# A change to a kernel

A Trainium2 kernel in Tile for eight cores. Each change is traced through the code before it is run; then its result is given, and at the end why.

## The inputs

From the reference program:

~~~python
kernel_name = 'mk_decoder_preln_d1_seqx_r4_23ee3c'
~~~

The reference program's inputs, by name, type and shape, before any split over the cores:

~~~text
x: bfloat16 [4, 512, 512]
ctx_512: bfloat16 [4, 512, 128]
L0_attn_weight_qkv: bfloat16 [3072, 512]
L0_attn_weight_proj: bfloat16 [512, 2048]
L0_ffn_gate_w: bfloat16 [8, 512]
L0_ffn_w1: bfloat16 [8, 352, 512]
L0_ffn_w2: bfloat16 [8, 352, 512]
L0_ffn_w3: bfloat16 [8, 512, 352]
L0_ffn_sw1: bfloat16 [704, 512]
L0_ffn_sw2: bfloat16 [704, 512]
L0_ffn_sw3: bfloat16 [512, 704]
~~~

## The kernel

This version passes the check below.

~~~python
from contextlib import ExitStack
from itertools import islice
import numpy as np
import concourse.bass as bass
from concourse import mybir
from concourse.libnrt import PhysicalAddress, get_dma_mask_from_physical, logical_to_physical_core_id
F32 = mybir.dt.float32
BF = mybir.dt.bfloat16
I32 = mybir.dt.int32
ALU = mybir.AluOpType
ACT = mybir.ActivationFunctionType
AX = mybir.AxisListType
POOL = mybir.EngineType.Pool
GROUPS = [list(range(8))]
EPS = 1e-5
SC = 1.0 / float(np.sqrt(128.0))
XSC = 0.25
MAGIC = 0x5F1FFFF9
SEED_C, SEED_D = 0.703952253, 2.38924456
NB = 11
NS = 6
REC_LO, REC_HI = float(np.exp(-60.0)), float(np.exp(40.0))
def input_shard_spec():
    b = ("core_a", "core_b")
    return {
        "x": (b, None, None),
        "ctx_512": (b, None, None),
        "L0_attn_weight_qkv": ("hbm", None),
        "L0_attn_weight_proj": (None, "hbm"),
        "L0_ffn_w1": ("hbm", None, None),
        "L0_ffn_w2": ("hbm", None, None),
        "L0_ffn_w3": ("hbm", None, None),
    }
def phys_of_rank(arm, r):
    first = arm.logical - arm.logical % 8
    return logical_to_physical_core_id(first + r, arm.node_id_4, trn_type="TRN2")
def engines_between(a, b):
    mask = get_dma_mask_from_physical(a, b)
    return [e for e in range(16) if mask >> e & 1]
def transfer(sem, dst_phys, engines, src, dst):
    pa = PhysicalAddress.from_phys(dst_phys)
    return bass.RemoteDMATransfer(
        dma_engine_mask=sum(1 << e for e in engines),
        srcs=[src],
        dsts=[bass.Dst(dst, rid=pa.rid, pnc=pa.pnc, write_sem=sem.sem)],
        alu_op=bass.HOSTGEN_ALU_COPY,
    )
def merge(*streams, until=None):
    live = [[start, k, gen, rate] for k, (gen, start, rate) in enumerate(streams)]
    while live:
        live.sort(key=lambda e: (e[0], e[1]))
        cost = next(live[0][2], None)
        if cost is None:
            if live.pop(0)[2] is until:
                return
        else:
            live[0][0] += cost * live[0][3]
def kernel(tc, ins, outs):
    nc = tc.nc
    x_d, ctx_d = ins["x"], ins["ctx_512"]
    wqkv_d, wp_d = ins["L0_attn_weight_qkv"], ins["L0_attn_weight_proj"]
    gate_d = ins["L0_ffn_gate_w"]
    w1_d, w2_d, w3_d = ins["L0_ffn_w1"], ins["L0_ffn_w2"], ins["L0_ffn_w3"]
    sw1_d, sw2_d, sw3_d = ins["L0_ffn_sw1"], ins["L0_ffn_sw2"], ins["L0_ffn_sw3"]
    out = outs[0]
    pid = nc.partition_id()
    half = pid % 2
    comb_own = [nc.dram_tensor("comb_own%d" % i, (8, 128), BF).ap() for i in range(2)]
    comb_peer = [nc.dram_tensor("comb_peer%d" % i, (8, 128), BF).ap() for i in range(2)]
    es = ExitStack()
    with es:
        big = es.enter_context(tc.tile_pool(name="big", bufs=1))
        wk = es.enter_context(tc.tile_pool(name="wk", bufs=3))
        sml = es.enter_context(tc.tile_pool(name="sml", bufs=2))
        ps = es.enter_context(tc.psum_pool(name="ps", bufs=1))
        def sc_tile():
            return ps.tile([128, 2, 512], F32, name="sc", tag="sc", bufs=2)
        def mm(shape, dt=F32):
            return ps.tile(shape, dt, name="mm", tag="mm", bufs=3)
        def acc_tile():
            return ps.tile([128, 512], F32, name="acc", tag="acc", bufs=1)
        flip = [0]
        def evict(o, i, eng=None):
            if eng is None:
                flip[0] ^= 1
                eng = "v" if flip[0] else "s"
            if eng == "v":
                nc.vector.tensor_copy(o, i)
            else:
                nc.scalar.copy(o, i)
        nc.scalar.preload_act_table_set("natural_log_exp_and_others")
        xb = big.tile([128, 4, 512], BF, name="xb")
        x_v = x_d[0, :, :].rearrange("(b p) c -> p b c", p=128)
        wqT = big.tile([128, 6144], BF, name="wqT", tag="wqT")[:].rearrange("p (k r) -> p k r", k=4)
        pT = big.tile([128, 8, 512], BF, name="pT", tag="pT")
        cn = big.tile([128, 4, 128], BF, name="cn")
        gn = big.tile([8, 512], BF, name="gn")
        w1T = big.tile([128, 4, NB * 128], BF, name="w1T")
        w2T = big.tile([128, 4, NB * 128], BF, name="w2T")
        s1T = big.tile([128, 4, NS * 128], BF, name="s1T")
        s2T = big.tile([128, 4, NS * 128], BF, name="s2T")
        w3n = big.tile([128, 4, 1408], BF, name="w3n")
        s3n = big.tile([128, 4, 768], BF, name="s3n")
        s3T = big.tile([128, NS, 512], BF, name="s3T")
        nc.sync.dma_start(out=xb[:, 0:2, :], in_=x_v[:, 0:2, :])
        for k in range(2):
            rows = slice(k * 768, (k + 1) * 768)
            nc.sync.dma_start_transpose(out=wqT[:, :, rows], in_=wqkv_d[rows, :])
            if k == 0:
                nc.sync.dma_start(out=xb[:, 2:4, :], in_=x_v[:, 2:4, :])
        nc.sync.dma_start_transpose(out=pT[:], in_=wp_d[:, :])
        nc.sync.dma_start(out=cn[:], in_=ctx_d[0, :, :].rearrange("(b p) c -> p b c", p=128))
        nc.sync.dma_start(out=gn[:], in_=gate_d[:, :])
        for t, d in ((s1T, sw1_d), (s2T, sw2_d)):
            nc.gpsimd.memset(t[:, :, 704:768], 0.0)
            nc.sync.dma_start_transpose(out=t[:, :, 0:704], in_=d[:, :])
        for t, d in ((w1T, w1_d), (w2T, w2_d)):
            nc.sync.dma_start_transpose(out=t[:], in_=d[:, :, :].flatten_outer_dims())
        nc.gpsimd.memset(s3n[:, :, 704:768], 0.0)
        nc.sync.dma_start(out=s3n[:, :, 0:704], in_=sw3_d[:, :].rearrange("(b p) i -> p b i", p=128))
        for cb in range(4):
            nc.sync.dma_start(
                out=w3n[:, cb, :].rearrange("p (e i) -> p e i", e=4),
                in_=w3_d[:, cb * 128:(cb + 1) * 128, :].rearrange("e p i -> p e i"),
            )
        ident = big.tile([128, 128], BF, name="ident")
        nc.gpsimd.memset(ident[:], 0.0)
        nc.gpsimd.affine_select(
            out=ident[:], in_=ident[:], compare_op=ALU.not_equal, fill=1.0,
            base=0, pattern=[[-1, 128]], channel_multiplier=1,
        )
        ones = big.tile([128, 128], BF, name="ones")
        nc.gpsimd.memset(ones[:], 1.0)
        keep = big.tile([128, 128], BF, name="keep")
        nc.gpsimd.memset(keep[:], 1.0)
        nc.gpsimd.affine_select(
            out=keep[:], in_=keep[:], compare_op=ALU.is_ge, fill=0.0,
            base=0, pattern=[[1, 128]], channel_multiplier=-1,
        )
        maskq = big.tile([128, 128], BF, name="maskq")
        nc.gpsimd.memset(maskq[:], 0.0)
        nc.gpsimd.affine_select(
            out=maskq[:], in_=maskq[:], compare_op=ALU.is_ge, fill=-1e30,
            base=0, pattern=[[-1, 128]], channel_multiplier=1,
        )
        gmask = big.tile([128, 8], F32, name="gmask")
        nc.gpsimd.memset(gmask[:], 1.0)
        nc.gpsimd.affine_select(
            out=gmask[:], in_=gmask[:], compare_op=ALU.is_ge, fill=0.0,
            base=0, pattern=[[-16, 8]], channel_multiplier=1,
        )
        nc.gpsimd.affine_select(
            out=gmask[:], in_=gmask[:], compare_op=ALU.is_ge, fill=0.0,
            base=15, pattern=[[16, 8]], channel_multiplier=-1,
        )
        epst = big.tile([128, 1], F32, name="epst")
        nc.vector.memset(epst[:], EPS)
        def ln_scale_act(src, tag):
            st = sml.tile([128, 6], F32, name="sta" + tag)
            mv = sml.tile([128, 1, 2], F32, name="mva" + tag)
            y = sml.tile([128, 1], F32, name="ya" + tag)
            nc.vector.bn_stats(st[:], src)
            nc.vector.bn_aggr(mv[:, 0, :], st[:])
            nc.scalar.activation(y[:], mv[:, 0, 1:2], ACT.Ln, bias=epst[:])
            nc.scalar.activation(y[:], y[:], ACT.Exp, scale=-0.5)
            return mv, y
        def ln_scale(src, tag):
            st = sml.tile([128, 6], F32, name="st" + tag)
            mv = sml.tile([128, 1, 2], F32, name="mv" + tag)
            ve = sml.tile([128, 1], F32, name="ve" + tag)
            y = sml.tile([128, 1], F32, name="y" + tag)
            a = sml.tile([128, 1], F32, name="a" + tag)
            nc.vector.bn_stats(st[:], src)
            nc.vector.bn_aggr(mv[:, 0, :], st[:])
            v = nc.vector
            v.tensor_scalar(ve[:], mv[:, 0, 1:2], EPS, None, ALU.add)
            v.tensor_scalar(y[:].bitcast(I32), ve[:].bitcast(I32), 1, None, ALU.logical_shift_right)
            v.tensor_scalar(y[:].bitcast(I32), y[:].bitcast(I32), -1.0, float(MAGIC), ALU.mult, ALU.add)
            for c1, c0 in ((-SEED_C, SEED_C * SEED_D), (-0.5, 1.5)):
                v.scalar_tensor_tensor(a[:], y[:], ve[:], y[:], ALU.mult, ALU.mult)
                v.tensor_scalar(a[:], a[:], c1, c0, ALU.mult, ALU.add)
                v.tensor_tensor(y[:], y[:], a[:], ALU.mult)
            return mv, y
        def bad_flag(rec, n):
            ok = sml.tile([128, n], F32, name="ok%d" % n)
            cnt = sml.tile([128, 1], F32, name="cnt")
            cb16 = sml.tile([128, 1], BF, name="cb16")
            nc.vector.tensor_scalar(ok[:], rec, REC_LO, None, ALU.is_ge)
            nc.vector.scalar_tensor_tensor(ok[:], rec, REC_HI, ok[:], ALU.is_le, ALU.mult)
            nc.vector.tensor_reduce(cnt[:], ok[:], AX.X, ALU.min)
            nc.vector.tensor_copy(cb16[:], cnt[:])
            return cb16, n
        def misc(wide):
            return sc_tile()[:, 0, :] if wide else mm([128, 512])[:]
        def add_flag(cb16_n, wide=False):
            cb16, n = cb16_n
            fl = sml.tile([128, 1], I32, name="fl")
            count = misc(wide)[:, 0:1]
            nc.tensor.matmul(count, ones[:], cb16[:], start=True, stop=True)
            nc.vector.tensor_scalar(fl[:], count, 127.5, None, ALU.is_lt)
            tc.mark_branch_hint_location("redo%d" % n, "LikelyTaken")
            return fl, n
        def when_bad(fl_n):
            fl, n = fl_n
            flag = nc.values_load(fl[0:1, 0:1], min_val=0, max_val=1)
            return tc.If(flag, preferred_fallthrough_block=True, label="redo%d" % n)
        def row_softmax(s, n, scale):
            mx = wk.tile([128, 1], F32, name="mx", bufs=2)
            p = wk.tile([128, 512], BF, name="pr", bufs=1)
            nc.vector.reduce_max(mx[:], s, axis=AX.X)
            nc.vector.tensor_scalar(mx[:], mx[:], -scale, None, ALU.mult)
            nc.scalar.activation(p[:, 0:n], s, ACT.Exp, scale=scale, bias=mx[:])
            return p
        def to_keys(p, n):
            pt = mm([128, 4, 128], BF)
            o = wk.tile([128, 4, 128], BF, name="pts", bufs=1)
            for j in range(n):
                nc.tensor.transpose(pt[:, j, :], p[:, j * 128:(j + 1) * 128], ident[:])
            nc.vector.tensor_copy(o[:, 0:n, :], pt[:, 0:n, :])
            return o
        def transpose4(src, dst, eng, wide=False):
            t = misc(wide).bitcast(BF)[:, 0:512].rearrange("p (k t) -> p k t", k=4)
            for k in range(4):
                nc.tensor.transpose(t[:, k, :], src[:, k * 128:(k + 1) * 128], ident[:])
            evict(dst, t, eng)
        xn = [big.tile([128, 2, 512], BF, name="xn%d" % h, tag="xn") for h in range(2)]
        xnT = [big.tile([128, 4, 256], BF, name="xnT%d" % h) for h in range(2)]
        qT = [big.tile([128, 2, 8, 128], BF, name="qT%d" % h) for h in range(2)]
        kT = [big.tile([128, 2, 256], BF, name="kT%d" % h) for h in range(2)]
        va = [big.tile([128, 2, 2, 129], BF, name="va%d" % h) for h in range(2)]
        oT = [big.tile([128, 8, 128], BF, name="oT%d" % i, tag="oT%d" % (i % 2)) for i in range(4)]
        pb = [big.tile([128, 2, 512], BF, name="pb%d" % h) for h in range(2)]
        x2 = [big.tile([128, 512], F32, name="x2_%d" % h) for h in range(2)]
        x3 = [big.tile([128, 512], F32, name="x3_%d" % h) for h in range(2)]
        recv1 = [big.tile([128, 512], BF, name="recv1_%d" % h) for h in range(2)]
        rec = [big.tile([128, n], F32, name="rec%d" % n) for n in (16, 48, 32)]
        def norm1(h):
            for u in range(2):
                i = 2 * h + u
                mv, y = ln_scale_act(xb[:, i, :], "1%d" % u)
                nc.vector.tensor_scalar(
                    xn[h][:, u, :], xb[:, i, :], mv[:, 0, 0:1], y[:], ALU.subtract, ALU.mult
                )
        def norm1_T(h, eng):
            for u in range(2):
                transpose4(xn[h][:, u, :], xnT[h][:, :, u * 128:(u + 1) * 128], eng)
        wqTv = wqT.rearrange("p k (g r) -> p k g r", g=2)
        def qkv(h, engs):
            ne = [0]
            def ev(o, i):
                evict(o, i, engs[ne[0] % len(engs)])
                ne[0] += 1
            nc.gpsimd.memset(va[h][:, :, :, 128:129], 1.0)
            for g in range(2):
                t = mm([128, 2, 256])
                for k in range(4):
                    r0 = g * 768 + 512
                    nc.tensor.matmul(
                        t[:, 0, :], wqT[:, k, r0:r0 + 128], xnT[h][:, k, :], start=(k == 0), stop=(k == 3)
                    )
                ev(kT[h][:, g, :], t[:, 0, :])
                yield 0.53
                for a in range(2):
                    t = mm([128, 2, 256])
                    for u in range(2):
                        r0 = g * 768 + (2 * a + u) * 128
                        for k in range(4):
                            nc.tensor.matmul(
                                t[:, u, :], wqT[:, k, r0:r0 + 128], xnT[h][:, k, :], start=(k == 0), stop=(k == 3)
                            )
                    hd = g * 4 + 2 * a
                    ev(
                        qT[h][:, :, hd:hd + 2, :].rearrange("p b u t -> p u b t"),
                        t[:].rearrange("p u (b t) -> p u b t", b=2),
                    )
                    yield 1.05
            t = mm([128, 2, 2, 128])
            for u in range(2):
                for k in range(4):
                    nc.tensor.matmul(
                        t[:, u, :, :], xnT[h][:, k, u * 128:(u + 1) * 128], wqTv[:, k, :, 640:768],
                        start=(k == 0), stop=(k == 3),
                    )
            ev(va[h][:, :, :, 0:128], t[:])
            yield 1.05
        def attn_scores(i, g):
            p = wk.tile([128, 4, 4, 128], BF, name="p", bufs=3)
            for j0 in range(0, i + 1, 2):
                n = min(2, i + 1 - j0)
                s = sc_tile()
                for u in range(n):
                    j = j0 + u
                    nc.tensor.matmul(
                        s[:, u, :], kT[j // 2][:, g, (j % 2) * 128:(j % 2 + 1) * 128],
                        qT[i // 2][:, i % 2, 4 * g:4 * g + 4, :].rearrange("p r t -> p (r t)"),
                        start=True, stop=True,
                    )
                nc.scalar.activation(
                    p[:, j0:j0 + n, :, :].rearrange("p j r t -> p j (r t)"), s[:, 0:n, :], ACT.Exp, scale=SC
                )
            nc.vector.tensor_tensor(
                p[:, i, :, :], p[:, i, :, :], keep[:].unsqueeze(1).to_broadcast([128, 4, 128]), ALU.mult
            )
            return p
        def rec1_of(i):
            return rec[i // 2][:, (i % 2) * 8:(i % 2 + 1) * 8]
        def attn_values(i, g, p):
            on = wk.tile([128, 4, 128], BF, name="on")
            rc = rec1_of(i)
            for a in range(2):
                o = mm([128, 2, 129])
                for u in range(2):
                    for j in range(i + 1):
                        nc.tensor.matmul(
                            o[:, u, :], p[:, j, 2 * a + u, :], va[j // 2][:, j % 2, g, :],
                            start=(j == 0), stop=(j == i),
                        )
                hd = 4 * g + 2 * a
                nc.vector.reciprocal(rc[:, hd:hd + 2].unsqueeze(2), o[:, :, 128:129])
                nc.vector.tensor_tensor(
                    on[:, 2 * a:2 * a + 2, :], o[:, :, 0:128],
                    rc[:, hd:hd + 2].unsqueeze(2).to_broadcast([128, 2, 128]), ALU.mult,
                )
            return on
        def attn_out(i, g, on, eng=None):
            transpose4(on[:].rearrange("p r d -> p (r d)"), oT[i][:, 4 * g:4 * g + 4, :], eng)
        def proj(i):
            t = mm([128, 512])
            for hd in range(8):
                nc.tensor.matmul(t[:], oT[i][:, hd, :], pT[:, hd, :], start=(hd == 0), stop=(hd == 7))
            slot = half if i % 2 == 0 else 1 - half
            nc.vector.tensor_copy(pb[i // 2][:, bass.ds(slot, 1), :].rearrange("p s c -> p (s c)"), t[:])
        def attention_units(h, values_done=None):
            todo = [(2 * h + u, g) for u in range(2) for g in range(2)]
            s_q, v_q = [], []
            for n in range(len(todo) + 2):
                if n < len(todo):
                    i, g = todo[n]
                    s_q.append((i, g, attn_scores(i, g)))
                    yield 0.26 * (i + 1)
                if 1 <= n <= len(todo):
                    i, g, p = s_q[n - 1]
                    v_q.append((i, g, attn_values(i, g, p)))
                    if n == len(todo) and values_done:
                        values_done()
                    yield 0.27 * (i + 1)
                if n >= 2:
                    i, g, on = v_q[n - 2]
                    attn_out(i, g, on, "v")
                    yield 0.26
                    if g == 1:
                        proj(i)
                        yield 2.1
        def safe_attention(h):
            with tc.For_i(0, 2) as g, tc.For_i(0, 4) as r:
                hd, gg = bass.ds(g * 4 + r, 1), bass.ds(g, 1)
                for u in range(2):
                    i = 2 * h + u
                    n = (i + 1) * 128
                    s = sc_tile()
                    for j in range(i + 1):
                        nc.tensor.matmul(
                            s[:, 0, j * 128:(j + 1) * 128], qT[h][:, u, hd, :].rearrange("p h t -> p (h t)"),
                            kT[j // 2][:, gg, (j % 2) * 128:(j % 2 + 1) * 128].rearrange("p g t -> p (g t)"),
                            start=True, stop=(j < i),
                        )
                    nc.tensor.matmul(s[:, 0, i * 128:n], ident[:], maskq[:], start=False, stop=True)
                    pt = to_keys(row_softmax(s[:, 0, 0:n], n, SC), i + 1)
                    o = mm([128, 129])
                    for j in range(i + 1):
                        nc.tensor.matmul(
                            o[:], pt[:, j, :], va[j // 2][:, j % 2, gg, :].rearrange("p g d -> p (g d)"),
                            start=(j == 0), stop=(j == i),
                        )
                    r_ = wk.tile([128, 1], F32, name="r1", bufs=2)
                    on = wk.tile([128, 128], BF, name="on1", bufs=2)
                    nc.vector.reciprocal(r_[:], o[:, 128:129])
                    nc.vector.tensor_scalar(on[:], o[:, 0:128], r_[:], None, ALU.mult)
                    t = mm([128, 128], BF)
                    nc.tensor.transpose(t[:], on[:], ident[:])
                    nc.vector.tensor_copy(oT[i][:, hd, :].rearrange("p h t -> p (h t)"), t[:])
            for u in range(2):
                proj(2 * h + u)
        ctxT = big.tile([128, 512], BF, name="ctxT")
        vx = big.tile([128, 4, 8, 17], BF, name="vx")
        q2 = [big.tile([128, 4, 128], BF, name="q2_%d" % h) for h in range(2)]
        q2z = [big.tile([128, 8, 512], BF, name="q2z%d" % h, tag="q2z%d" % h) for h in range(2)]
        def context():
            t = mm([128, 512], BF)
            for tb in range(4):
                nc.tensor.transpose(t[:, tb * 128:(tb + 1) * 128], cn[:, tb, :], ident[:])
            evict(ctxT[:], t[:], "s")
            nc.gpsimd.memset(vx[:, :, :, 16:17], 1.0)
            nc.gpsimd.tensor_copy(vx[:, :, :, 0:16], cn[:].rearrange("p t (g d) -> p t g d", g=8))
        def add_own(h):
            nc.vector.tensor_tensor(
                x2[h][:], xb[:, bass.ds(2 * h + half, 1), :].rearrange("p s c -> p (s c)"), pb[h][:, 0, :], ALU.add
            )
        def norm2_rows(h):
            nc.vector.tensor_tensor(x2[h][:], x2[h][:], recv1[h][:], ALU.add)
            mv, y = ln_scale_act(x2[h][:], "2") if h == 0 else ln_scale(x2[h][:], "2")
            xn2 = wk.tile([128, 512], BF, name="xn2", bufs=1)
            nc.vector.tensor_scalar(
                xn2[:].rearrange("p (r g d) -> p g r d", r=4, g=8),
                x2[h][:].rearrange("p (g r d) -> p g r d", g=8, r=4),
                mv[:, 0, 0:1], y[:], ALU.subtract, ALU.mult,
            )
            return xn2
        def norm2_T(h, xn2):
            transpose4(xn2[:], q2[h][:], "v")
            for g in range(8):
                (nc.gpsimd if g in (5, 6, 7) else nc.vector).tensor_scalar(
                    q2z[h][:, g, :], q2[h][:].rearrange("p r t -> p (r t)"), gmask[:, g:g + 1], None, ALU.mult
                )
        def rec2_of(h):
            return rec[1][:, 16:48] if h == 0 else rec[2][:]
        def cross_units(h):
            rc = rec2_of(h).rearrange("p (g r) -> p g r", g=8)
            prev = None
            o = None
            for n in range(9):
                ps_ = []
                if n < 8:
                    for j0 in range(0, 4, 2):
                        s = sc_tile()
                        for u in range(2):
                            j = j0 + u
                            nc.tensor.matmul(
                                s[:, u, :], ctxT[:, j * 128:(j + 1) * 128], q2z[h][:, n, :], start=True, stop=True
                            )
                        px = wk.tile([128, 2, 4, 128], BF, name="px", bufs=5)
                        nc.scalar.activation(px[:].rearrange("p j r t -> p j (r t)"), s[:], ACT.Exp, scale=XSC)
                        ps_.append(px)
                        yield 0.52
                if prev is not None:
                    g = n - 1
                    if g % 4 == 0:
                        o = mm([128, 4, 4, 17])
                    for r in range(4):
                        for j in range(4):
                            nc.tensor.matmul(
                                o[:, g % 4, r, :], prev[j // 2][:, j % 2, r, :], vx[:, j, g, :],
                                start=(j == 0), stop=(j == 3),
                            )
                    if g % 4 == 3:
                        add_cross(h, g // 4, o, rc[:, g - 3:g + 1, :])
                    yield 0.45
                prev = ps_
        def add_cross(h, gq, o, rc):
            tmp = wk.tile([128, 4, 4, 16], F32, name="tmp", bufs=2)
            nc.vector.reciprocal(rc.unsqueeze(3), o[:, :, :, 16:17])
            nc.vector.tensor_tensor(
                tmp[:], o[:, :, :, 0:16], rc.unsqueeze(3).to_broadcast([128, 4, 4, 16]), ALU.mult
            )
            cols = slice(gq * 256, (gq + 1) * 256)
            nc.vector.tensor_tensor(x3[h][:, cols], x2[h][:, cols], tmp[:].rearrange("p g r d -> p (g r d)"), ALU.add)
        def safe_cross(h):
            qv = q2z[h][:].rearrange("p g (r t) -> p (g r) t", r=4)
            with tc.For_i(0, 8) as g, tc.For_i(0, 4) as r:
                s = sc_tile()
                nc.tensor.matmul(
                    s[:, 0, :], qv[:, bass.ds(g * 4 + r, 1), :].rearrange("p g t -> p (g t)"), ctxT[:],
                    start=True, stop=True,
                )
                pt = to_keys(row_softmax(s[:, 0, :], 512, XSC), 4)
                o = mm([128, 17])
                for j in range(4):
                    nc.tensor.matmul(
                        o[:], pt[:, j, :], vx[:, j, bass.ds(g, 1), :].rearrange("p g d -> p (g d)"),
                        start=(j == 0), stop=(j == 3),
                    )
                rc = wk.tile([128, 1], F32, name="r2", bufs=2)
                cols = bass.ds(g * 64 + r * 16, 16)
                nc.vector.reciprocal(rc[:], o[:, 16:17])
                nc.vector.scalar_tensor_tensor(x3[h][:, cols], o[:, 0:16], rc[:], x2[h][:, cols], ALU.mult, ALU.add)
        xT = [big.tile([128, 2, 4, 128], BF, name="xT%d" % h) for h in range(2)]
        gT = big.tile([128, 4, 8], BF, name="gT")
        cT = [big.tile([128, 128], BF, name="cT%d" % h) for h in range(2)]
        cpd = big.tile([128, 128], BF, name="cpd")
        nc.gpsimd.memset(cpd[:], 0.0)
        tv = big.tile([128, 8], F32, name="tv")
        nc.gpsimd.memset(tv[:], 3e38)
        def gate():
            t = mm([128, 4, 8], BF)
            for k in range(4):
                nc.tensor.transpose(t[:, k, :], gn[:, k * 128:(k + 1) * 128], ident[0:8, 0:8])
            evict(gT[:], t[:], "s")
        def norm3_rows(h):
            mv, y = ln_scale(x3[h][:], "3")
            xn3 = wk.tile([128, 512], BF, name="xn3", bufs=1)
            nc.vector.tensor_scalar(xn3[:], x3[h][:], mv[:, 0, 0:1], y[:], ALU.subtract, ALU.mult)
            return xn3
        def norm3_T(h, xn3, wide=True):
            transpose4(xn3[:], xT[h][:, 0, :, :], "v", wide)
        def norm3(h):
            norm3_T(h, norm3_rows(h))
        def router(h, wide=False):
            router_logits(h, wide)
            router_T(h, wide)
        def router_logits(h, wide=False):
            ls = sml.tile([128, 8], F32, name="ls")
            m8 = sml.tile([128, 8], F32, name="m8")
            mr = sml.tile([128, 8], F32, name="mr")
            ex = sml.tile([128, 8], F32, name="ex")
            sm = sml.tile([128, 1], F32, name="sm")
            lg = misc(wide)[:, 0:8]
            for k in range(4):
                nc.tensor.matmul(lg, xT[h][:, 0, k, :], gT[:, k, :], start=(k == 0), stop=(k == 3))
            nc.vector.tensor_copy(ls[:], lg)
            nc.vector.max(m8[:], ls[:])
            nc.vector.tensor_copy(tv[:, 0:2], m8[:, 0:2])
            nc.vector.match_replace(mr[:], tv[:], ls[:], 3e38)
            nc.vector.tensor_scalar(ls[:], ls[:], m8[:, 0:1], None, ALU.subtract)
            nc.scalar.activation(ex[:], ls[:], ACT.Exp)
            nc.vector.reduce_sum(sm[:], ex[:], axis=AX.X)
            nc.vector.reciprocal(sm[:], sm[:])
            nc.vector.tensor_scalar(mr[:], mr[:], 3e38, None, ALU.is_ge)
            nc.vector.scalar_tensor_tensor(cpd[:, 0:8], ex[:], sm[:], mr[:], ALU.mult, ALU.mult)
        def router_T(h, wide=False):
            t = misc(wide).bitcast(BF)[:, 0:128]
            nc.tensor.transpose(t, cpd[:], ident[:])
            evict(cT[h][:], t, "v")
        cbx = [[big.tile([128, NB, 128], BF, name="cbx%d_%d" % (h, s)) for s in range(2)] for h in range(2)]
        def spread_weights(h, slot, src):
            dst = cbx[h][slot]
            for e in range(4):
                row = src[bass.ds(half * 4 + e, 1), :]
                lo, hi = 352 * e, 352 * (e + 1)
                while lo < hi:
                    b, p = divmod(lo, 128)
                    if p == 0 and hi - lo >= 128:
                        n = (hi - lo) // 128
                        nc.sync.dma_start(out=dst[:, b:b + n, :], in_=row.unsqueeze(1).to_broadcast([128, n, 128]))
                        lo += n * 128
                    else:
                        m = min(128 - p, hi - lo)
                        nc.sync.dma_start(out=dst[p:p + m, b, :], in_=row.to_broadcast([m, 128]))
                        lo += m
        def pair_send(stream, pieces):
            dsts = [d for d, _ in pieces]
            with tc.collective(replica_groups=GROUPS, shared_outs=dsts, sems=1, stream=stream) as cc:
                for arm in tc.SwitchCoreId([POOL], n=128):
                    phys = arm.pa.phys
                    engs = engines_between(phys, phys ^ 1)
                    cut = 2 if len(pieces) > 1 else 0
                    cc.remote_dma_fused([
                        transfer(cc.sems[0], phys ^ 1, engs[cut:] if k == 0 else engs[:cut], s, d)
                        for k, (d, s) in enumerate(pieces)
                    ])
                cc.wait_inc(cc.sems[0], 16, acquire=dsts)
        def transpose_out_weights(w3T):
            for src, dst, nblk in ((s3n, s3T, NS), (w3n, w3T, NB)):
                for b in range(nblk):
                    t = mm([128, 4, 128], BF)
                    for cb in range(4):
                        nc.tensor.transpose(t[:, cb, :], src[:, cb, b * 128:(b + 1) * 128], ident[:])
                    evict(dst[:, b, :], t[:].rearrange("p k c -> p (k c)"), "vs"[b % 2])
                    yield 0.26
        def ffn_units(xs, parts):
            late = []
            def down():
                hw, n, b, w3, acc, first, last = late.pop(0)
                for u in range(n):
                    nc.tensor.matmul(
                        acc, hw[:, u, :], w3[:, b + u, :], start=(first and u == 0), stop=(last and u == n - 1)
                    )
                return 0.26 * n
            for wa, wb, w3, nblk, cb, acc, first, last in parts:
                for b in range(0, nblk, 2):
                    n = min(2, nblk - b)
                    h = mm([128, 2, 2, 128])
                    for u in range(n):
                        for v, w in ((0, wa), (1, wb)):
                            for k in range(4):
                                nc.tensor.matmul(
                                    h[:, u, v, :], w[:, k, (b + u) * 128:(b + u + 1) * 128], xs[:, k, :],
                                    start=(k == 0), stop=(k == 3),
                                )
                    th = wk.tile([128, 4, 128], F32, name="th")
                    hT = wk.tile([128, 4, 128], BF, name="hT")
                    nc.scalar.activation(th[:, 0:n, :], h[:, 0:n, 0, :], ACT.Tanh, scale=0.5)
                    nc.vector.scalar_tensor_tensor(th[:, 0:n, :], th[:, 0:n, :], 1.0, h[:, 0:n, 0, :], ALU.add, ALU.mult)
                    nc.vector.scalar_tensor_tensor(hT[:, 0:n, :], th[:, 0:n, :], 0.5, h[:, 0:n, 1, :], ALU.mult, ALU.mult)
                    hw = hT
                    if cb is not None:
                        hw = wk.tile([128, 4, 128], BF, name="hw")
                        nc.gpsimd.tensor_tensor(hw[:, 0:n, :], hT[:, 0:n, :], cb[:, b:b + n, :], ALU.mult)
                    late.append((hw, n, b, w3, acc, first and b == 0, last and b + n == nblk))
                    yield 0.53 * n
                    if len(late) > 2:
                        yield down()
            while late:
                yield down()
        def ffn_quads(parts, done):
            late, left = [], []
            def down(hw, n, b, w3, accs, c, first, last):
                w = 512 // len(accs)
                for u in range(n):
                    nc.tensor.matmul(
                        accs[c], hw[:, u, :], w3[:, b + u, c * w:(c + 1) * w],
                        start=(first and u == 0), stop=(last and u == n - 1),
                    )
            def pop():
                k, args, accs, ends = late.pop(0)
                for c in range(len(accs)):
                    down(*args, accs, c, *ends)
                if k is not None:
                    done[k]()
            for k, (xs, (b0, b1), wa, wb, w3, _, cb, accs, first, last) in enumerate(parts):
                for b in range(b0, b1, 4):
                    n = min(4, b1 - b)
                    h = sc_tile()[:].rearrange("p a (u v t) -> p (a u) v t", u=2, v=2)
                    for u in range(n):
                        for v, w in ((0, wa), (1, wb)):
                            for kk in range(4):
                                nc.tensor.matmul(
                                    h[:, u, v, :], w[:, kk, (b + u) * 128:(b + u + 1) * 128], xs[:, kk, :],
                                    start=(kk == 0), stop=(kk == 3),
                                )
                    if len(late) > 1:
                        pop()
                    th = wk.tile([128, 4, 128], F32, name="th")
                    hT = wk.tile([128, 4, 128], BF, name="hT")
                    nc.scalar.activation(th[:, 0:n, :], h[:, 0:n, 0, :], ACT.Tanh, scale=0.5)
                    nc.vector.scalar_tensor_tensor(th[:, 0:n, :], th[:, 0:n, :], 1.0, h[:, 0:n, 0, :], ALU.add, ALU.mult)
                    nc.vector.scalar_tensor_tensor(hT[:, 0:n, :], th[:, 0:n, :], 0.5, h[:, 0:n, 1, :], ALU.mult, ALU.mult)
                    hw = hT
                    if cb is not None:
                        hw = wk.tile([128, 4, 128], BF, name="hw")
                        nc.vector.tensor_tensor(hw[:, 0:n, :], hT[:, 0:n, :], cb[:, b:b + n, :], ALU.mult)
                    end = b + n == b1
                    late.append((k if end else None, (hw, n, b, w3), accs, (first and b == b0, last and end)))
            for c in range(len(late[-1][2])):
                left.append([lambda a=args, t=accs, c=c, e=ends: down(*a, t, c, *e) for _, args, accs, ends in late])
            return left
        def shared(acc, first, last):
            return (s1T, s2T, s3T, NS, None, acc, first, last)
        w3T_ = []
        def experts(h, slot, acc, first, last):
            return (w1T, w2T, w3T_[0], NB, cbx[h][slot], acc, first, last)
        norm1(0)
        norm1_T(0, "v")
        q0 = qkv(0, "s")
        next(q0)
        norm1(1)
        merge((q0, 0, 1))
        norm1_T(1, "s")
        q1 = qkv(1, "sv")
        fl = []
        merge((attention_units(0, lambda: fl.append(bad_flag(rec[0][:], 16))), 0, 1), (q1, 0, 1.4))
        context()
        gate()
        fl = add_flag(fl[0])
        with when_bad(fl):
            safe_attention(0)
        add_own(0)
        pair_send("e1a", [(recv1[0][:], pb[0][:, 1, :])])
        def cross0():
            xn2 = norm2_rows(0)
            yield 0
            norm2_T(0, xn2)
            yield 0.3
            yield from cross_units(0)
        w3T = big.tile([128, 6144], BF, name="w3T", tag="wqT")[:, 0:NB * 512].rearrange("p (b c) -> p b c", c=512)
        w3T_.append(w3T)
        down_T = transpose_out_weights(w3T)
        merge((attention_units(1), 0, 1), (cross0(), 5, 1), (islice(down_T, 8), 8, 6))
        with tc.manual_schedule(engines={mybir.EngineType.PE}):
            fl = bad_flag(rec[1][:], 48)
            xn3 = norm3_rows(0)
            for _ in range(4):
                next(down_T)
            fl = add_flag(fl, True)
            for _ in down_T:
                pass
            norm3_T(0, xn3)
        with when_bad(fl):
            safe_attention(1)
            safe_cross(0)
            norm3(0)
        add_own(1)
        pair_send("e1b", [(recv1[1][:], pb[1][:, 1, :])])
        recv3 = [big.tile([128, 512], BF, name="recv3_%d" % h) for h in range(2)]
        yp = [pb[h][:, 0, :] for h in range(2)]
        own0 = acc_tile()
        def step(gen, cost):
            while cost > 0:
                cost -= next(gen, 1e9)
        def stream():
            yield from ffn_units(
                xT[0][:, 0, :, :], [shared(own0[:], True, False), experts(0, 0, own0[:], False, True)]
            )
            nc.vector.tensor_tensor(x3[0][:], x3[0][:], own0[:], ALU.add)
            peer0 = acc_tile()
            yield from ffn_units(xT[0][:, 1, :, :], [experts(0, 1, peer0[:], True, True)])
            evict(yp[0], peer0[:], "s")
        st, cross1 = stream(), cross_units(1)
        with tc.manual_schedule(engines={mybir.EngineType.DVE, mybir.EngineType.PE}):
            xn2 = norm2_rows(1)
            step(st, 3.1)
            norm2_T(1, xn2)
            router(0)
        pair_send("e2a", [(xT[0][:, 1, :, :], xT[0][:, 0, :, :]), (comb_peer[0], cT[0][0:8, :])])
        nc.sync.dma_start(out=comb_own[0], in_=cT[0][0:8, :])
        spread_weights(0, 0, comb_own[0])
        spread_weights(0, 1, comb_peer[0])
        merge((st, 0, 1), (cross1, 0, 0.8), until=cross1)
        with tc.manual_schedule(engines={mybir.EngineType.PE}):
            fl = bad_flag(rec[2][:], 32)
            xn3 = norm3_rows(1)
            step(st, 2)
            fl = add_flag(fl, True)
            step(st, 2)
            norm3_T(1, xn3)
            step(st, 2)
            router_logits(1, True)
            step(st, 2.5)
            router_T(1, True)
        with when_bad(fl):
            safe_cross(1)
            norm3(1)
            router(1)
        pair_send("e2b", [(xT[1][:, 1, :, :], xT[1][:, 0, :, :]), (comb_peer[1], cT[1][0:8, :])])
        nc.sync.dma_start(out=comb_own[1], in_=cT[1][0:8, :])
        spread_weights(1, 1, comb_peer[1])
        spread_weights(1, 0, comb_own[1])
        fin0 = big.tile([128, 512], BF, name="fin0")
        fin1 = [big.tile([128, 256], BF, name="fin1_%d" % c) for c in range(2)]
        out_v = out[:, :, :].rearrange("b (i h p) c -> i h p b c", h=2, i=2)
        def gather(name, h, pieces, engines):
            collected = [every for _, every, _ in pieces]
            with tc.collective(replica_groups=GROUPS, shared_outs=collected, sems=len(pieces), stream=name) as cc:
                for arm in tc.SwitchCoreId([POOL], n=512):
                    rank, phys = arm.logical % 8, arm.pa.phys
                    dst = phys_of_rank(arm, 0)
                    if rank == 0:
                        cc.wait_entry_barrier(synchronizes=collected)
                    for sem, (mine, every, cols) in zip(cc.sems, pieces):
                        if rank:
                            cc.remote_dma_fused([
                                transfer(sem, dst, engines_between(phys, dst)[:8], mine, every[:, rank, :])
                            ])
                        else:
                            cc.wait_inc(sem, 56, acquire=[every])
            for mine, every, cols in pieces:
                got = every.rearrange("p (b h) c -> p h b c", h=2)
                engines[0].dma_start(out=out_v[h, 0][:, 0:1, cols], in_=mine.unsqueeze(1))
                engines[0].dma_start(out=out_v[h, 1][:, :, cols], in_=got[:, 1, :, :])
                engines[1].dma_start(out=out_v[h, 0][:, 1:4, cols], in_=got[:, 0, 1:4, :])
        merge((st, 0, 1))
        with tc.manual_schedule():
            own1, peer1 = [mm([128, 256]) for _ in range(2)], mm([128, 512])
            own1, peer1 = [t[:] for t in own1], [peer1[:]]
            def send_first():
                nc.vector.tensor_tensor(fin0[:], x3[0][:], recv3[0][:], ALU.add)
                gather("g0", 0, [(fin0[:], pT[:], slice(0, 512))], [nc.sync, nc.sync])
            def send_peer():
                evict(yp[1], peer1[0], "s")
                pair_send("e3b", [(recv3[1][:], yp[1])])
            pair_send("e3a", [(recv3[0][:], yp[0])])
            own_x, peer_x = xT[1][:, 0, :, :], xT[1][:, 1, :, :]
            left = ffn_quads([
                (own_x, (0, 4), *shared(own1, True, False)),
                (peer_x, (0, NB), *experts(1, 1, peer1, True, True)),
                (own_x, (0, NB), *experts(1, 0, own1, False, False)),
                (own_x, (4, NS), *shared(own1, False, True)),
            ], [send_first, send_peer, lambda: None])
            for c in range(2):
                left[c].pop(0)()
                nc.tensor.matmul(own1[c], ident[:], recv3[1][:, c * 256:(c + 1) * 256], start=False, stop=False)
                left[c].pop(0)()
                cols = slice(c * 256, (c + 1) * 256)
                nc.vector.tensor_tensor(fin1[c][:], x3[1][:, cols], own1[c], ALU.add)
            gather("g1", 1, [
                (fin1[c][:], q2z[c][:, :, 0:256], slice(c * 256, (c + 1) * 256)) for c in range(2)
            ], [nc.sync, nc.scalar])
~~~

## The check

Each version is built for the chip and then run in the instruction-level simulator with its race detector on. The run must end, and the outputs must be finite and agree with the reference within bounds. A version can fail by a data race, a semaphore race, a deadlock, NaN or inf, wrong values, a read of memory that it has not written, or a refusal by the build. The simulator fills memory that was never written with NaN and refuses most reads of bytes that still belong to an earlier tile. Tile gives a tile its slot at its first write; tiles of one tag take their slots in the order in which the code first writes them, while other ready work may be reordered; a deadlock over slots is found when the kernel is built. The race detector takes semaphore waits and drains, with what follows from them, as order. Queue order serves between TensorE's matmuls and transposes, except in the row-tile case below; on another engine it does not order a compute instruction's write after an earlier compute instruction's read, whatever the distance. It also counts as data races, when nothing orders them, two engines on one PSUM bank and 32-partition quadrant, reads included; two matmuls from different row tiles of one tiling mode into one bank and quadrant; and two Pool instructions in which different Q7 cores both read or both write the same 16 partitions, the cores being counted from each operand's start partition. A wait on an engine's compute instruction covers its earlier compute instructions. Most reads of SBUF or PSUM bytes last written under another tensor's name are refused, padding included.

## Change 1, to the kernel above

~~~diff
--- before.py
+++ after.py
@@ -1,5 +1,5 @@
 from contextlib import ExitStack
-from itertools import islice
+from itertools import chain, islice
 import numpy as np
 import concourse.bass as bass
 from concourse import mybir
@@ -170,16 +170,19 @@
             ve = sml.tile([128, 1], F32, name="ve" + tag)
             y = sml.tile([128, 1], F32, name="y" + tag)
             a = sml.tile([128, 1], F32, name="a" + tag)
+            nv = sml.tile([128, 2], F32, name="nv" + tag)
             nc.vector.bn_stats(st[:], src)
             nc.vector.bn_aggr(mv[:, 0, :], st[:])
             v = nc.vector
             v.tensor_scalar(ve[:], mv[:, 0, 1:2], EPS, None, ALU.add)
             v.tensor_scalar(y[:].bitcast(I32), ve[:].bitcast(I32), 1, None, ALU.logical_shift_right)
+            steps = ((-SEED_C, SEED_C * SEED_D), (-0.5, 1.5))
+            for k, (c1, _) in enumerate(steps):
+                v.tensor_scalar(nv[:, k:k + 1], mv[:, 0, 1:2], EPS, c1, ALU.add, ALU.mult)
             v.tensor_scalar(y[:].bitcast(I32), y[:].bitcast(I32), -1.0, float(MAGIC), ALU.mult, ALU.add)
-            for c1, c0 in ((-SEED_C, SEED_C * SEED_D), (-0.5, 1.5)):
-                v.scalar_tensor_tensor(a[:], y[:], ve[:], y[:], ALU.mult, ALU.mult)
-                v.tensor_scalar(a[:], a[:], c1, c0, ALU.mult, ALU.add)
-                v.tensor_tensor(y[:], y[:], a[:], ALU.mult)
+            for k, (_, c0) in enumerate(steps):
+                v.scalar_tensor_tensor(a[:], y[:], nv[:, k:k + 1], y[:], ALU.mult, ALU.mult)
+                v.scalar_tensor_tensor(y[:], a[:], c0, y[:], ALU.add, ALU.mult)
             return mv, y
         def bad_flag(rec, n):
             ok = sml.tile([128, n], F32, name="ok%d" % n)
@@ -647,39 +650,56 @@
         norm1_T(1, "s")
         q1 = qkv(1, "sv")
         fl = []
-        merge((attention_units(0, lambda: fl.append(bad_flag(rec[0][:], 16))), 0, 1), (q1, 0, 1.4))
-        context()
-        gate()
-        fl = add_flag(fl[0])
+        PE = {mybir.EngineType.PE}
+        att0 = attention_units(0, lambda: fl.append(bad_flag(rec[0][:], 16)))
+        att1 = attention_units(1, lambda: fl.append(bad_flag(rec[1][:, 0:16], 16)))
+        merge((islice(att0, 12), 0, 1), (q1, 0, 1.4))
+        with tc.manual_schedule(engines=PE):
+            next(att1)
+            next(att0)
+            fl = add_flag(fl.pop())
+            next(att0)
+            next(att1)
+            context()
+            gate()
         with when_bad(fl):
             safe_attention(0)
         add_own(0)
         pair_send("e1a", [(recv1[0][:], pb[0][:, 1, :])])
-        def cross0():
-            xn2 = norm2_rows(0)
+        def norm2(h):
+            xn2 = norm2_rows(h)
             yield 0
-            norm2_T(0, xn2)
+            norm2_T(h, xn2)
             yield 0.3
-            yield from cross_units(0)
-        w3T = big.tile([128, 6144], BF, name="w3T", tag="wqT")[:, 0:NB * 512].rearrange("p (b c) -> p b c", c=512)
+        w3T = big.tile([128, 6144], BF, name="w3T", tag="wqT")[:].rearrange("p (b c) -> p b c", c=512)
         w3T_.append(w3T)
         down_T = transpose_out_weights(w3T)
-        merge((attention_units(1), 0, 1), (cross0(), 5, 1), (islice(down_T, 8), 8, 6))
-        with tc.manual_schedule(engines={mybir.EngineType.PE}):
-            fl = bad_flag(rec[1][:], 48)
+        cross0, cross1 = chain(norm2(0), cross_units(0)), cross_units(1)
+        fl = []
+        merge((islice(att1, 10), 0, 1), (islice(cross0, 7), 5, 1), (islice(down_T, 6), 6, 6))
+        with tc.manual_schedule(engines=PE):
+            fl = add_flag(fl.pop())
+            for _ in att1:
+                pass
+        with when_bad(fl):
+            safe_attention(1)
+        add_own(1)
+        pair_send("e1b", [(recv1[1][:], pb[1][:, 1, :])])
+        merge((cross0, 0, 1), (islice(down_T, 6), 0, 4), (norm2(1), 6, 1))
+        with tc.manual_schedule(engines=PE):
+            fl = bad_flag(rec[1][:, 16:48], 32)
             xn3 = norm3_rows(0)
-            for _ in range(4):
-                next(down_T)
-            fl = add_flag(fl, True)
+            for _ in range(3):
+                next(cross1)
+            fl = add_flag(fl)
             for _ in down_T:
                 pass
-            norm3_T(0, xn3)
+            for _ in range(2):
+                next(cross1)
+            norm3_T(0, xn3, False)
         with when_bad(fl):
-            safe_attention(1)
             safe_cross(0)
             norm3(0)
-        add_own(1)
-        pair_send("e1b", [(recv1[1][:], pb[1][:, 1, :])])
         recv3 = [big.tile([128, 512], BF, name="recv3_%d" % h) for h in range(2)]
         yp = [pb[h][:, 0, :] for h in range(2)]
         own0 = acc_tile()
@@ -694,32 +714,33 @@
             peer0 = acc_tile()
             yield from ffn_units(xT[0][:, 1, :, :], [experts(0, 1, peer0[:], True, True)])
             evict(yp[0], peer0[:], "s")
-        st, cross1 = stream(), cross_units(1)
+        st = stream()
         with tc.manual_schedule(engines={mybir.EngineType.DVE, mybir.EngineType.PE}):
-            xn2 = norm2_rows(1)
-            step(st, 3.1)
-            norm2_T(1, xn2)
-            router(0)
+            router_logits(0)
+            step(st, 1)
+            step(cross1, 1.4)
+            step(st, 2)
+            router_T(0)
         pair_send("e2a", [(xT[0][:, 1, :, :], xT[0][:, 0, :, :]), (comb_peer[0], cT[0][0:8, :])])
         nc.sync.dma_start(out=comb_own[0], in_=cT[0][0:8, :])
         spread_weights(0, 0, comb_own[0])
         spread_weights(0, 1, comb_peer[0])
-        merge((st, 0, 1), (cross1, 0, 0.8), until=cross1)
-        with tc.manual_schedule(engines={mybir.EngineType.PE}):
+        merge((st, 0, 1), (cross1, 0, 0.7), until=cross1)
+        with tc.manual_schedule(engines=PE):
             fl = bad_flag(rec[2][:], 32)
             xn3 = norm3_rows(1)
             step(st, 2)
             fl = add_flag(fl, True)
-            step(st, 2)
+            step(st, 3)
             norm3_T(1, xn3)
-            step(st, 2)
-            router_logits(1, True)
-            step(st, 2.5)
-            router_T(1, True)
         with when_bad(fl):
             safe_cross(1)
             norm3(1)
-            router(1)
+        with tc.manual_schedule():
+            step(st, 1)
+            router_logits(1, True)
+            merge((st, 0, 1))
+            router_T(1, True)
         pair_send("e2b", [(xT[1][:, 1, :, :], xT[1][:, 0, :, :]), (comb_peer[1], cT[1][0:8, :])])
         nc.sync.dma_start(out=comb_own[1], in_=cT[1][0:8, :])
         spread_weights(1, 1, comb_peer[1])
@@ -747,7 +768,6 @@
                 engines[0].dma_start(out=out_v[h, 0][:, 0:1, cols], in_=mine.unsqueeze(1))
                 engines[0].dma_start(out=out_v[h, 1][:, :, cols], in_=got[:, 1, :, :])
                 engines[1].dma_start(out=out_v[h, 0][:, 1:4, cols], in_=got[:, 0, 1:4, :])
-        merge((st, 0, 1))
         with tc.manual_schedule():
             own1, peer1 = [mm([128, 256]) for _ in range(2)], mm([128, 512])
             own1, peer1 = [t[:] for t in own1], [peer1[:]]
~~~

### Trace

1. The hunks, in order.
 - Import of `chain`.
 - `ln_scale`: new tile `nv` [128,2] F32 in `sml`; the Newton step is folded into two vector instructions.
 - Attention 0 is cut at 12 units; `att1` starts early; the flag for h=1 now covers `rec[1][:, 0:16]`.
 - `cross0` is a chain cut at 7; `e1b` moves up; `down_T` is cut 6, 6 and the rest; `safe_attention(1)` gets its own If; the cross flag covers `rec[1][:, 16:48]`; `norm3_T(0)` uses tag `mm`.
 - `cross1` starts before the If; the router is split.
 - `router(1)` leaves the If, and the rest of `st` runs before `e2b`.

2. `ln_scale`. Does the algebra hold? `nv[k] = (var+EPS)*c1`, `a = y*nv*y`, `y = (a+c0)*y`. The old form was `y*(c1*ve*y*y + c0)`, which is the same value. Both columns of `nv` are written before their reads as [P,1] F32 scalars. `ve` still feeds the shift seed. The tags `nv2` and `nv3` are new and tiny, and `ok48` disappears, so space does not grow in any way that matters.

3. Yields of `attention_units`. n=0 gives 1, n=1 gives 2 (total 3), n=2 gives 3 (6), n=3 gives 4 with proj (10), n=4 gives 2 (12), n=5 gives 2 (14). `islice(att0, 12)` therefore ends after `values_done` and `attn_out(1,0)`. Does `islice` swallow a 13th unit? It stops on its count without advancing the generator. The two later `next(att0)` calls give `attn_out(1,1)` and `proj(1)`. Both are issued before `safe_attention(0)`, `add_own(0)` and `e1a`. `fl.pop()` finds one entry, because `bad_flag` ran at n=4 after `rec[0][:, 8:16]` was filled.

4. `att1` takes two units before the If: scores (2,0) and (2,1). Both need `kT[0]`, `kT[1]` and `qT[1]`; `q1` is exhausted by the merge above. Tag `p` has 3 bufs and att0's values are all done, so two live tiles fit.

5. `oT` tags: `oT[2]` shares `oT0` with `oT[0]`, and tag bufs is 1. Could `oT[2]` be written while `safe_attention(0)` still needs `oT[0]`? Its first write is `attn_out(2,0)`, att1's unit at n=2, which is issued after the If. The same holds for `oT[3]` against `oT[1]`. No overlap.

6. The closure: the lambda appends to the kernel variable `fl`. After the first flag `fl` is a tuple; `fl = []` rebinds it before att1 reaches n=4. Ten more units bring att1 from 2 to 12, past `values_done`, with `rec[1][:, 0:16]` filled by four `attn_values`. The remaining two units are `attn_out(3,1)` and `proj(3)`, ahead of the If and `e1b`.

7. `islice(cross0, 7)`: norm2 gives 2 units, cross n=0 gives 2, n=1 gives 2 scores and one value unit. So `o = mm([128, 4, 4, 17])` has been written for g=0 and stays live across the If with `safe_attention(1)`. Three `mm` slots, one held. Inside the loop `pt`, `o` and `t` are each emptied by a vector instruction before long; at most two are wanted at once. In the passing code cross units already hold `o` over four groups while attention takes `mm` tiles, so two slots keep moving. The `px` tag then holds n=1's two tiles of 5. PSUM is 4+3+1 = 8 banks, unchanged. `o`'s groups are complete per r, and a start matmul clears bits only, so g=0's data survive later groups.

8. `down_T` yields 6+11 = 17: 6 write `s3T`, 6 write `w3T` blocks 0 to 5, the last 5 are drained in the manual block. `w3T` takes the slot of `wqT`, whose last readers, in `qkv`, precede. The view now has 12 blocks, and `range(NB)` with 11 is all that is written and read; block 11 is never read.

9. `norm2(1)` runs after `add_own(1)` and `e1b`, which acquires `recv1[1]`. `xn2` has one buffer; `norm2_T(0)` read it inside the first 7 units. `q2z[1]` is then written before cross1's scores. Pool waits in `e1b` only for the peer's send, and that send needs no later Pool work, so no circle forms.

10. Cross flag block: three cross1 units hold 3 `px`, then two more units reach value g=0; 4 `px` at most, within 5. `bad_flag` reads `rec[1][:, 16:48]`, complete since the merge exhausted cross0. PE order is the code order: the flag matmul waits on vector work whose PE inputs lie earlier. `o` of cross1 stays live across `safe_cross(0)`, which needs one `mm` tile at a time; `norm3(0)` there uses `sc`.

11. DVE and PE block: `step(cross1, 1.4)` subtracts 0.52, 0.52, 0.45, so three units, ending in value g=1. `px` live peaks at 4. `st` gives one chunk, then two, leaving three `hT` in `late` with 3 bufs; the next resume does `down` first. Could DVE order circle with ACT? `router_logits(0)` waits for an Exp that depends only on its own earlier vector work. The code order itself is a valid order.

12. Tail: `until=cross1` still names the bare generator. `router_logits(1)` reads `xT[1][:, 0]` after the If that may rewrite it; `cpd` stays untouched until `router_T(1)`. In `st`, `peer0` takes the sole `acc` slot after the add into `x3[0]` that precedes it in code. `yp[0]` is written before `e3a`. The closing `mm` tiles `own1` twice and `peer1` find three free slots.

13. Labels: `redo16` and `redo32` are now each used by two Ifs and two hint marks, where the old names 16, 48, 32 were distinct. `ok16` and `ok32` simply share tags. Whether a repeated label is refused cannot be told from the printed lines, and the Trainium skill does not say; each mark still precedes its own If.

14. Weighing: no fault is established. The riskiest new access is the `o` tile of `mm` held across an If with loops; it is closed by the two remaining slots, each emptied by the vector copy that follows. The repeated labels stay as a small build risk. The forecast is that the run ends with right values.

Verdict before the run: it passes the check (chance of passing: 73 in 100).

### Result

The version deadlocked.

~~~text
concourse.bass_interp.DeadlockException: Deadlock detected!
Tile mm_1103 (needed by I-1068, BassTileConditionalBlock from kernel.py::684) is waiting for a slot of tag 'mm' (without tag= or offset=, a tile's tag is its name) of pool 'ps' (bufs=3); only 1 of that tag's slots is held (by mm_948), but this control-flow block can't start until as many are free as its body uses.
If the tiles on a line above must be live at the same time, raise bufs= for their tag or give some of them another tag.
Core 0, ins I-1170, InstTensorTensor from kernel.py::399 deadlocked waiting for instruction I-1169, InstTensorCopy from kernel.py::335 to complete in instruction I-1170
Core 0, ins I-1174, BassTileSwitchBlock from kernel.py::545 deadlocked waiting for instruction I-1169, InstTensorCopy from kernel.py::335 to complete in instruction I-1174
Core 0, ins I-1303, InstRemoteWaitInc from kernel.py::553 deadlocked waiting for instruction I-1199, InstRemoteDMAHostgenTriggerAnt from kernel.py::549 to start in instruction I-1303
Core 0, ins I-1303, InstRemoteWaitInc from kernel.py::553 deadlocked waiting for instruction I-1262, InstRemoteDMAHostgenTriggerAnt from kernel.py::549 to start in instruction I-1303
~~~

## Trying a fix

The block at line 684 cannot start because mm_948 holds one of three mm slots. `islice(cross0, 7)` takes two units of norm2, four score units and the first value unit. That value unit writes `o = mm([128, 4, 4, 17])`, which lives until `add_cross` after g=3, beyond the If. `safe_attention(1)` has pt, o and t per u, then proj tiles, so its body uses all three slots. The block waits for `o`; the later value units that would free `o` are behind it. I-1170, I-1174 and I-1303 likely only follow. Step 7 wrongly let the body manage with two slots. The repair must leave no mm tile live here, so the cut moves before the value unit. The `o` of cross1 may stay: `safe_cross(0)` has only two mm tiles, and `norm3(0)` uses sc.

~~~diff
--- before.py
+++ after.py
@@ -677,5 +677,5 @@
         cross0, cross1 = chain(norm2(0), cross_units(0)), cross_units(1)
         fl = []
-        merge((islice(att1, 10), 0, 1), (islice(cross0, 7), 5, 1), (islice(down_T, 6), 6, 6))
+        merge((islice(att1, 10), 0, 1), (islice(cross0, 6), 5, 1), (islice(down_T, 6), 6, 6))
         with tc.manual_schedule(engines=PE):
             fl = add_flag(fl.pop())
~~~

Six units end after the fourth score unit. Four px tiles of five buffers stay live, and the If body uses none; all three mm slots can drain. The value unit then opens the next merge before any new score. At the cross If one mm slot is held and at most two are used, which fits three. The main risk is a later order or race fault that the deadlock hid in the moved sends and router. Chance of passing: 80 in 100.

The patched version passed the check.

The run confirms that ending `cross0` after its fourth score unit cures the fault; the patched version was not run on a chip. It also passes with the `o` of `cross1` open across the If of `safe_cross(0)`, so that place needed no mending. That the other waits followed from this block is borne out, since none remains. The patch gives up only the g=0 value unit's place ahead of `safe_attention(1)`.

## Why change 1 failed

The rule comes from the message: a control-flow block starts only when as many slots of a tag are free as its body uses. A tile opened before the block, not used in its body and with its last reader held behind it, is therefore subtracted from `bufs` for the whole wait. Two free slots did not suffice for `safe_attention(1)`, and two did suffice for `safe_cross(0)`.

In the passing kernel, the merge exhausted `cross0` before the If, and `cross1` had not begun, so no `o` was open at any block.

On a chip. The build stops while the instructions are being ordered, so no program exists and nothing reaches a chip.

The trace in hindsight. Step 7 counted the seventh unit rightly and saw that `o` "stays live across the If with `safe_attention(1)`", then closed the matter with "two slots keep moving", taking the body's demand as its peak of live tiles. Nothing checked what a block needs before it may start. The supporting comparison was true but did not carry over: in the passing kernel cross units and `attention_units(1)` shared `mm` as straight-line code.

Step 10 reasons the same way: "needs one `mm` tile at a time" describes flow inside `safe_cross(0)`, whose body writes two `mm` tiles. Its conclusion holds all the same, because one held slot and two used ones make three. Step 14 named the right access but rested on step 7.

Step 9 has Pool waiting in `e1b` for the peer's send, which is also false, though harmless here: `cc.wait_inc` as called only declares the coming count and holds no engine, and later reads and writes of `recv1[1]` on this core wait for it.

Step 13's doubt about repeated labels is settled by the run: the patched version keeps both `redo16` and both `redo32`.

To carry over. When a change leaves pool tiles open across an If or another control-flow block, list the pool tiles written before the block, not used in its body and last read after it by work that stays behind it, and subtract them from the tag's `bufs` before comparing with all the slots the block's body uses, not with its momentary need.
